# A change to a kernel

A Trainium2 kernel in raw Bass. Each change is traced through the code before it is run; then its result is given, and at the end why.

## The inputs

From the reference program:

~~~python
kernel_name = 'mk_decoder_preln_d1_seqx_r4_5e4649'
~~~

The reference program's inputs, by name, type and shape:

~~~text
x: float32 [4, 512, 512]
itok_BxS_13_99985: int32 [4, 512]
ctx_2048: float32 [4, 512, 512]
L0_attn_g_norm: float32 [512]
L0_attn_Wq: float32 [512, 2048]
L0_attn_Wkv: float32 [512, 256]
L0_attn_Wout: float32 [2048, 512]
L0_attn_g_out: float32 [512]
L0_ffn_w1: float32 [2048, 512]
L0_ffn_w2: float32 [512, 2048]
~~~

## The kernel

This version passes the check below. Parts that the changes do not touch are left out, as marked.

~~~python
import math
from contextlib import ExitStack
import numpy as np
import concourse.bass as bass
from concourse import mybir
F32 = mybir.dt.float32
F16 = mybir.dt.float16
BF16 = mybir.dt.bfloat16
I32 = mybir.dt.int32
U32 = mybir.dt.uint32
ALU = mybir.AluOpType
ACT = mybir.ActivationFunctionType
AX = mybir.AxisListType
RADD = bass.bass_isa.ReduceOp.add
P = 128
B, N, D = 4, 512, 512
HEADS, DH = 16, 128
DC = D // P
NT = N // P
TILES = B * NT
HID = 2048
# ... lines 22 to 24 left out
ROW = D + 2
EPS = 1e-5
WS = 64.0
# ... lines 28 to 30 left out
MAGIC = 1.5 * 2.0 ** 23
# ... lines 32 to 35 left out
def decoder_layer(nc, x, ids, ctx_w, g_norm, Wq, Wkv, Wout, g_out, w1, w2, out):
    stack = ExitStack()
    def sb(name, shape, dt):
        return stack.enter_context(nc.sbuf_tensor(name, shape, dt))
    def ps(name, shape, dt):
        return stack.enter_context(nc.psum_tensor(name, shape, dt))
    with stack:
# ... lines 43 to 47 left out
        X = sb("X", [P, TILES, ROW], F32)
# ... lines 49 to 51 left out
        WKV = sb("WKV", [P, 2 * DC * 2 * DH], F16)
# ... lines 53 to 60 left out
        SQL = sb("SQL", [P, N], F16)
        RN = sb("RN", [P, N], F32)
        QN = sb("QN", [P, N], F32)
        QT = sb("QT", [P, 2, 2 * N], F16)
# ... lines 65 to 72 left out
        identb = sb("identb", [P, P], BF16)
# ... lines 74 to 81 left out
        half4 = sb("half4", [P, NT], F32)
        tmp4 = sb("tmp4", [P, NT], F32)
        idi = sb("idi", [P, TILES], I32)
        tok = sb("tok", [P, TILES], I32)
        sc = RD
        scm = sb("scm", [P, E * TILES], BF16)
        posu = sb("posu", [P, TILES], U32)
        wsum = sb("wsum", [P, 2 * HEADS], F32)
# ... lines 90 to 96 stand in the diff
        HR = ST[:, 1536:2048].bitcast(F16)
        SO = ST[:, 0:1024].bitcast(F16).rearrange("p (a n) -> p a n", a=2)
        P32 = PW[:, 0:2048]
        PH = PW[:, 2048:4096].bitcast(BF16)
        PL = PW[:, 4096:6144].bitcast(F16)
        XHL = PW[:, 0:2048].bitcast(F16)
        STB = PW[:, 2048:4096]
        S = ps("S", [P, 4 * 512], F32)
        QB = ps("QB", [P, 512], F32)
        RB = ps("RB", [P, 512], F32)
        OB = ps("OB", [P, 512], F32)
        WB = ps("WB", [P, 512], F32)
        TB = [b[:, :].bitcast(F16) for b in (WB, QB, OB, RB)]
        def sems(*names):
            return [stack.enter_context(nc.semaphore(n)) for n in names]
        (x_in, g_in, ids_in, wa_in, wb_in, wo_conv, w_hi, w_lo) = sems(
            "x_in", "g_in", "ids_in", "wa_in", "wb_in", "wo_conv", "w_hi", "w_lo")
        wo_in = sems("wo_in0", "wo_in1")
        side_in = sems("side_in0", "side_in1")
        side_out = sems("side_out0", "side_out1")
        (side_used, side_a, side_b, side_hi, side_done, w_total, w_scale) = sems(
            "side_used", "side_a", "side_b", "side_hi", "side_done", "w_total", "w_scale")
        (ct_in, ht_in, w1t_in, w2t_in, x_sorted) = sems("ct_in", "ht_in", "w1t_in", "w2t_in", "x_sorted")
        (z_ps, silu, gu, gu_hi, gu_lo, gt_ps, gt, y_ps, mask, x3) = sems(
# ... lines 121 to 134 stand in the diff
            "stat", "mean_var", "rstd", "xg_c", "xg_ready", "xhi", "xlo", "xt_ps", "xt_ready")
        (k_ps, k_sq, k_sqh, k_sql, kss_ps, k_ln, k_rn, k_n, k_hi, k_lo, v_ps, v_hi, v_lo) = sems(
            "k_ps", "k_sq", "k_sqh", "k_sql", "kss_ps", "k_ln", "k_rn", "k_n", "k_hi", "k_lo", "v_ps",
            "v_hi", "v_lo")
        (q_ps, q_sq, q_sqh, q_sql, qss_ps, q_ln, q_rn, q_n, q_hi, q_lo) = sems(
            "q_ps", "q_sq", "q_sqh", "q_sql", "qss_ps", "q_ln", "q_rn", "q_n", "q_hi", "q_lo")
        s_ps = sems("s_ps0", "s_ps1")
        p_exp = sems("p_exp0", "p_exp1")
        p_hi = sems("p_hi0", "p_hi1")
        p_lo = sems("p_lo0", "p_lo1")
        (d_a, d_b, d_sum, d_hi, d_lo, den_ps, den_ln, den_r, o_ps, o_n, o_hi, o_lo) = sems(
            "d_a", "d_b", "d_sum", "d_hi", "d_lo", "den_ps", "den_ln", "den_r", "o_ps", "o_n", "o_hi",
            "o_lo")
        (out_ps, ostat, omv, orstd, out_read, og, x2, hstat, hmv, hrstd, h_f, h_hi, h_lo) = sems(
            "out_ps", "ostat", "omv", "orstd", "out_read", "og", "x2", "hstat", "hmv", "hrstd", "h_f",
            "h_hi", "h_lo")
        (row_out, h_out, xs_in) = sems("row_out", "h_out", "xs_in")
        def wq(s, c, h):
            return R1[:, bass.ds(s * DC * HEADS * DH + c * HEADS * DH + h * DH, DH)]
        def wkv(s, c, j):
            a = (s * DC + c) * 2 * DH + j * DH
            return WKV[:, a:a + DH]
        def xt(s, c):
            return XT[:, (s * DC + c) * N:(s * DC + c + 1) * N]
        def split_products(o, lh, ll, rh, rl, first, last):
            nc.tensor.matmul(o, lh, rh, start=first, stop=False)
            nc.tensor.matmul(o, lh, rl, start=False, stop=False)
            return nc.tensor.matmul(o, ll, rh, start=False, stop=last)
# ... lines 163 to 165 left out
        def heads(eng, b, begin, step):
            n0 = eng.snap(b * HEADS) if not isinstance(b, int) else b * HEADS
            begin(n0)
            step(n0, 0, 0, nxt=True, cur=True, prev=False, prev2=False)
            step(n0, 1, 1, nxt=True, cur=True, prev=True, prev2=False)
            step(n0, 2, 0, True, True, True, True)
            with eng.Fori(3, HEADS - 2, 2) as h:
                step(n0, h, 1, True, True, True, True)
                step(n0, h + 1, 0, True, True, True, True)
            step(n0, HEADS - 1, 1, False, True, True, True)
            step(n0, HEADS, 0, False, False, True, True)
            step(n0, HEADS + 1, 1, False, False, False, True)
        def pairs(eng, step):
            step(0, 0, True, False, False, False)
            step(1, 1, True, True, False, False)
            for j in range(2, 6):
                step(j, j % 2, True, True, True, False)
            with eng.Fori(6, 18, 2) as j:
                step(j, 0, True, True, True, True)
                step(j + 1, 1, True, True, True, True)
            step(18, 0, True, True, True, True)
# ... lines 187 to 204 stand in the diff
        W1T = R3[:, 0:8192].bitcast(BF16)
        W2T = R3[:, 8192:16384].bitcast(BF16)
        def side_count(b, h, par):
            return (HEADS + (b - 1) * (HEADS // 2) + 1) * 16 + h * 8 - 8 * par
        @block.sync
        def _(sp):
            def load_x(b):
                sp.dma_start(X[:, b * NT:(b + 1) * NT, 0:D],
                             x[b].rearrange("(t p) d -> p t d", p=P)).then_inc(x_in, 16)
            def load_wq(dst, g, sem):
                sp.dma_start(dst, Wq[:, g * 512:(g + 1) * 512].rearrange("(c p) n -> p c n", p=P)
                             ).then_inc(sem, 16)
            sta = ST[:, :].rearrange("p (c n) -> p c n", c=DC)
            stb = STB.rearrange("p (c n) -> p c n", c=DC)
            load_x(0)
            sp.dma_start(ST[:, 0:DC * 2 * DH].rearrange("p (c n) -> p c n", c=DC),
                         Wkv.rearrange("(c p) n -> p c n", p=P)).then_inc(wa_in, 16)
            sp.dma_start(GN[:, :], g_norm.partition_broadcast(P)).then_inc(g_in, 16)
            sp.dma_start(GO[:, :], g_out.partition_broadcast(P)).then_inc(g_in, 16)
            load_wq(stb, 0, wb_in)
            sp.dma_start(idi[:, :], ids.rearrange("b (t p) -> p (b t)", p=P),
                         allow_slow_non_contiguous=True).then_inc(ids_in, 16)
            for g in range(1, 4):
                sp.wait_ge(w_lo, g)
                load_wq(sta if g % 2 else stb, g, wa_in if g % 2 else wb_in)
            for b in range(1, B):
                sp.wait_ge(x_in, b * 16)
# ... lines 232 to 235 left out
            sp.wait_ge(w_lo, 5)
            def wout_and_sums(h2):
                for par in range(2):
                    h = h2 + par
                    sp.wait_ge(wo_conv, h - par)
                    sp.dma_start(ST[:, par * D:(par + 1) * D], Wout[bass.ds(h * DH, DH), :]
                                 ).then_inc(wo_in[par], 16)
                    sp.wait_ge(side_used, h * 2)
# ... lines 244 to 251 left out
            for b, src, dst, width in ((1, w1_p, w1_tern, D), (2, w2_p, w2t_p, D),
                                       (3, ctx_p, ctx_split, 2 * D)):
                sp.wait_ge(x2, b * NT)
                if b == 1:
                    sp.wait_ge(side_used, 2 * HEADS)
                def pieces(h2):
                    for par in range(2):
                        sp.wait_ge(side_done, (b - 1) * HEADS + h2)
                        sp.dma_start(XG[:, par, :], src[bass.ds(h2 + par, 1)].rearrange("a p n -> p (a n)")
                                     ).then_inc(side_in[par], 16)
                    for par in range(2):
                        sp.wait_ge(side_done, (b - 1) * HEADS + h2 + par + 1)
                        sp.dma_start(dst[bass.ds((h2 + par) * P, P), :],
# ... lines 265 to 267 left out
                with sp.Fori(2, HEADS - 1, 2) as h2:
                    pieces(h2)
            for par in range(2):
                sp.wait_ge(side_out[par], 3 * HEADS // 2 * 16)
            sp.wait_ge(q_ps, B * HEADS)
            for e in range(E):
                sp.dma_start_transpose(
                    R1[:, e * 4096:(e + 1) * 4096].rearrange("p (a f) -> p a f", f=F),
                    ctx_split[e * F:(e + 1) * F, :]).then_inc(ct_in, 16)
            sp.wait_ge(out_ps, TILES)
            sp.wait_ge(row_out, TILES * 16)
            sp.wait_ge(h_out, TILES * 16)
            for t in range(TILES):
                sp.dma_start_transpose(
                    R2[:, t * 1024:(t + 1) * 1024].rearrange("p (a f) -> p a f", f=P),
                    sorted_h[t * P:(t + 1) * P, :]).then_inc(ht_in, 16)
                if t == 0:
                    sp.dma_start(X[:, :, :], sorted_rows.rearrange("(t p) n -> p t n", p=P)
                                 ).then_inc(x_sorted, 16)
            w1t = R3[:, 0:8192].bitcast(BF16).rearrange("p (c h) -> p c h", c=DC)
# ... lines 288 to 293 stand in the diff
                for i in range(NT):
                    pe.wait_ge(xlo, b * NT + i + 1)
                    for s in range(2):
                        for c in range(DC):
                            last = nc.tensor.transpose(
                                TB[i][:, (s * DC + c) * P:(s * DC + c + 1) * P],
                                XHL[:, (i * 2 + s) * D + c * P:(i * 2 + s) * D + (c + 1) * P],
                                ident16[:, :])
                    last.then_inc(xt_ps, 1)
            def keys_values(b):
                pe.wait_ge(xt_ready, b * NT + NT)
                for c in range(DC):
                    last = split_products(WB[:, :], wkv(0, c, 0), wkv(1, c, 0), xt(0, c), xt(1, c),
                                          c == 0, c == DC - 1)
                last.then_inc(k_ps, 1)
                for t in range(NT):
                    for c in range(DC):
                        ts = slice(t * P, (t + 1) * P)
                        last = split_products(OB[:, ts], xt(0, c)[:, ts], xt(1, c)[:, ts],
                                              wkv(0, c, 1), wkv(1, c, 1), c == 0, c == DC - 1)
                last.then_inc(v_ps, 1)
                pe.wait_ge(k_sql, b + 1)
                nc.tensor.matmul(RB[:, :], onesb[:, :], SQH[:, :], start=True, stop=False)
                nc.tensor.matmul(RB[:, :], onesb[:, :], SQL[:, :], start=False, stop=True
                                 ).then_inc(kss_ps, 1)
            def query(n0, h):
                pe.wait_ge(q_n, n0 + h)
                for c in range(DC):
                    last = split_products(QB[:, :], wq(0, c, h), wq(1, c, h), xt(0, c), xt(1, c),
                                          c == 0, c == DC - 1)
                last.then_inc(q_ps, 1)
# ... lines 325 to 338 left out
            def step(n0, h, par, nxt, cur, prev, prev2):
                if nxt:
                    query(n0, h + 1)
                if cur:
                    pe.wait_ge(q_lo, n0 + h + 1)
                    for half in range(2):
                        pe.wait_ge(p_exp[half], n0 + h)
                        for j in (2 * half, 2 * half + 1):
                            js = slice(j * P, (j + 1) * P)
                            last = split_products(
                                S[:, j * 512:(j + 1) * 512], KT[:, j * P:(j + 1) * P],
                                KT[:, N + j * P:N + (j + 1) * P], QT[:, par, 0:N], QT[:, par, N:2 * N],
                                True, True)
                        last.then_inc(s_ps[half], 1)
                if nxt:
                    if prev2:
                        pe.wait_ge(den_ln, n0 + h - 1)
                    query_squares(n0, h + 1)
                if prev:
                    op = 1 - par
                    pe.wait_ge(o_n, n0 + h - 1)
                    for half in range(2):
                        pe.wait_ge(p_lo[half], n0 + h)
                        for j in (2 * half, 2 * half + 1):
                            a = op * 2048 + j * 512
                            last = split_products(
                                OB[:, :], V[:, j * P:(j + 1) * P], V[:, N + j * P:N + (j + 1) * P],
                                PH[:, a:a + 512], PL[:, a:a + 512], j == 0, j == 3)
                    last.then_inc(o_ps, 1)
                    pe.wait_ge(d_lo, n0 + h)
                    if nxt:
                        pe.wait_ge(q_ln, n0 + h + 2)
                    elif not cur:
                        pe.wait_ge(den_ln, n0 + h - 1)
                    else:
                        pe.wait_ge(den_ln, n0 + h - 1)
                    nc.tensor.matmul(RB[:, :], onesb[:, :], DSH[:, :], start=True, stop=False)
                    nc.tensor.matmul(RB[:, :], onesb[:, :], DSL[:, :], start=False, stop=True
                                     ).then_inc(den_ps, 1)
            def project(b, n0):
                for i in range(NT):
                    for h in range(HEADS):
# ... lines 381 to 386 left out
                        last = split_products(
                            S[:, i * 512:(i + 1) * 512], R3[:, a:a + P], R3[:, a + N:a + N + P],
                            R2[:, w:w + D], R2[:, w + D:w + 2 * D], h == 0, h == HEADS - 1)
                    last.then_inc(out_ps, 1)
# ... lines 391 to 411 left out
            def up(j, par):
# ... lines 413 to 416 left out
                for c in range(DC):
                    lhs = [R2[:, bass.ds(t * 1024 + (s_ * DC + c) * P, P)] for s_ in range(2)]
                    last = split_products(S[:, par * 512:(par + 1) * 512], lhs[0], lhs[1],
                                          expert_rows(e, 0, c), expert_rows(e, 1, c), c == 0, c == DC - 1)
                last.then_inc(z_ps, 1)
            def turn(j, par):
                bank = (WB, RB)[par]
                pe.wait_ge(gu_lo, j + 1)
                if not (isinstance(j, int) and j < 2):
                    pe.wait_ge(gt, j - 1)
                for f in range(F // P):
                    fs = slice(f * P, (f + 1) * P)
                    nc.tensor.transpose(bank[:, 0:256].bitcast(BF16)[:, fs], SQH[:, fs], identb[:, :])
                    last = nc.tensor.transpose(bank[:, 256:512].bitcast(F16)[:, fs], SQL[:, fs],
                                               ident16[:, :])
                last.then_inc(gt_ps, 1)
            def down(j, par):
                e = pe.value_load(table[0:1, bass.ds(j, 1)], min_val=0, max_val=E - 1)
                pe.wait_ge(gt, j + 1)
                if not (isinstance(j, int) and j < 2):
                    pe.wait_ge(x3, j - 1)
                for f in range(F // P):
                    fs = slice(f * P, (f + 1) * P)
                    last = split_products((QB, OB)[par][:, :], QT[:, par, 0:N].bitcast(BF16)[:, fs],
                                          QT[:, par, N:2 * N][:, fs], expert_rows(e, 0, f),
                                          expert_rows(e, 1, f), f == 0, f == F // P - 1)
                last.then_inc(y_ps, 1)
            def pair_step(j, par, z, t, y, f):
                if z:
                    up(j, par)
                if t:
                    turn(j - 1, 1 - par)
                if y:
                    down(j - 2, par)
# ... lines 451 to 508 stand in the diff
            def transposed(b):
                for i in range(NT):
                    act.wait_ge(xt_ps, b * NT + i + 1)
                    nc.scalar.activation(
                        XT[:, :].rearrange("p (s t) -> p s t", t=N)[:, :, i * P:(i + 1) * P],
                        TB[i].rearrange("p (s t) -> p s t", t=P), ACT.Copy).then_inc(xt_ready, 1)
            def keys_values(b):
                act.wait_ge(k_ps, b + 1)
                act.wait_ge(q_sql, b * HEADS)
                nc.scalar.activation(SQ[:, :], WB[:, :], ACT.Square, scale=1.0 / WS).then_inc(k_sq, 1)
                act.wait_ge(qss_ps, b * HEADS)
                nc.scalar.activation(SQH[:, :], WB[:, :], ACT.Square, scale=1.0 / WS).then_inc(k_sqh, 1)
                act.wait_ge(v_ps, b + 1)
                nc.scalar.activation(V[:, 0:N], OB[:, :], ACT.Copy).then_inc(v_hi, 1)
                act.wait_ge(kss_ps, b + 1)
                act.wait_ge(q_n, b * HEADS)
                nc.scalar.activation(RN[:, :], RB[:, :], ACT.Ln, bias=eps_k, scale=2.0 ** -HK
                                     ).then_inc(k_ln, 1)
                act.wait_ge(k_ln, b + 1)
                nc.scalar.activation(RN[:, :], RN[:, :], ACT.Exp, bias=off_k, scale=-0.5
                                     ).then_inc(k_rn, 1)
                act.wait_ge(k_n, b + 1)
                nc.scalar.activation(KT[:, 0:N], QN[:, :], ACT.Copy).then_inc(k_hi, 1)
            def square(n0, h):
                act.wait_ge(q_ps, n0 + h + 1)
                nc.scalar.activation(SQ[:, :], QB[:, :], ACT.Square, scale=16.0 / WS).then_inc(q_sq, 1)
                act.wait_ge(qss_ps, n0 + h)
                nc.scalar.activation(SQH[:, :], QB[:, :], ACT.Square, scale=16.0 / WS
                                     ).then_inc(q_sqh, 1)
            def query_norm(n0, h):
                act.wait_ge(qss_ps, n0 + h + 1)
                act.wait_ge(q_n, n0 + h)
                nc.scalar.activation(RN[:, :], RB[:, :], ACT.Ln, bias=eps_q, scale=2.0 ** -HQ
# ... lines 542 to 545 left out
            def query_high(n0, h, par):
                act.wait_ge(q_n, n0 + h + 1)
                nc.scalar.activation(QT[:, par, 0:N], QN[:, :], ACT.Copy).then_inc(q_hi, 1)
# ... lines 549 to 555 left out
            def step(n0, h, par, nxt, cur, prev, prev2):
                if prev:
                    act.wait_ge(d_sum, n0 + h)
                    act.wait_ge(den_ps, n0 + h - 1)
                    nc.scalar.activation(DSH[:, :], DS[:, :], ACT.Copy).then_inc(d_hi, 1)
                if prev2:
                    act.wait_ge(den_ps, n0 + h - 1)
                    act.wait_ge(o_n, n0 + h - 2)
                    nc.scalar.activation(RD[:, :], RB[:, :], ACT.Ln, bias=zero, scale=2.0 ** -HD
                                         ).then_inc(den_ln, 1)
                    act.wait_ge(den_ln, n0 + h - 1)
                    nc.scalar.activation(RD[:, :], RD[:, :], ACT.Exp, bias=off_d, scale=-1.0
                                         ).then_inc(den_r, 1)
                    act.wait_ge(o_n, n0 + h - 1)
                    nc.scalar.activation(R3[:, bass.ds((h - 2) * 2 * N, N)], ON[:, :], ACT.Copy
                                         ).then_inc(o_hi, 1)
                if nxt:
                    square(n0, h + 1)
                if cur:
                    for half in range(2):
                        act.wait_ge(s_ps[half], n0 + h + 1)
                        act.wait_ge(p_lo[half], n0 + h)
                        act.wait_ge(d_sum, n0 + h)
                        nc.scalar.activation(P32[:, half * 1024:(half + 1) * 1024],
                                             S[:, half * 1024:(half + 1) * 1024], ACT.Exp,
                                             bias=off_p).then_inc(p_exp[half], 1)
                        if half == 0 and nxt:
                            query_norm(n0, h + 1)
                if nxt:
                    query_high(n0, h + 1, 1 - par)
                if cur and isinstance(n0, int) and n0 == (B - 1) * HEADS:
                    act.wait_ge(side_in[par], side_count(B - 1, h, par))
                    act.wait_ge(side_out[par], side_count(B - 1, h, par) - 16 * (HEADS + 1))
                    nc.scalar.activation(SO[:, par, 0:D], XG[:, par, :], ACT.Copy, scale=WS
                                         ).then_inc(side_hi, 1)
            def outputs(b, tiles):
                for i in tiles:
# ... lines 593 to 595 left out
                    nc.scalar.activation(HR[:, 0:D], HF[:, :], ACT.Copy).then_inc(h_hi, 1)
# ... lines 597 to 615 left out
            nc.scalar.activation(WKV[:, 0:DC * 2 * DH], ST[:, 0:DC * 2 * DH], ACT.Copy, scale=WS
# ... lines 617 to 619 left out
            for g in range(4):
                act.wait_ge(wa_in if g % 2 else wb_in, 16 * (g // 2 + 1 + g % 2))
                nc.scalar.activation(
                    R1[:, 0:DC * HEADS * DH].rearrange("p (c n) -> p c n", c=DC)[:, :, g * 512:(g + 1) * 512],
                    (ST[:, :] if g % 2 else STB).rearrange("p (c n) -> p c n", c=DC),
                    ACT.Copy, scale=WS).then_inc(w_hi, 1)
            for b in range(B):
                sequence(b, b + 1 < B)
            def pair_step(j, par, z, t, y, f):
                if z:
                    act.wait_ge(z_ps, j + 1)
                    if not (isinstance(j, int) and j < 1):
                        act.wait_ge(gu, j)
                    nc.scalar.activation(QN[:, :], S[:, par * 512:(par + 1) * 512], ACT.Silu,
                                         scale=1.0 / WS).then_inc(silu, 1)
                    act.wait_ge(gu, j + 1)
                    if not (isinstance(j, int) and j < 1):
# ... lines 637 to 669 stand in the diff
            def link(ins):
                seq[0] += 1
                ins.then_inc(dve_seq, 1)
                dve.wait_ge(dve_seq, seq[0])
            def routing():
                idf, eid, tmp = sc[:, 0:16], sc[:, 16:32], sc[:, 32:48]
                dve.wait_ge(ids_in, 16)
                link(nc.vector.tensor_copy(idf, idi[:, :]))
                link(nc.vector.tensor_scalar(eid, idf, float(VOCAB // E), None, ALU.is_ge))
                for e in range(2, E):
                    link(nc.vector.tensor_scalar(tmp, idf, float(e * (VOCAB // E)), None, ALU.is_ge))
                    link(nc.vector.tensor_tensor(eid, eid, tmp, ALU.add))
                for e in range(E):
                    link(nc.vector.tensor_scalar(scm[:, e * TILES:(e + 1) * TILES], eid, float(e), None,
                                                 ALU.is_equal))
                nc.vector.tensor_copy(X[:, :, D:D + 1], eid.unsqueeze(2)).then_inc(counts, 1)
                dve.wait_ge(pool_seq, 1)
                nc.vector.tensor_copy(X[:, :, D + 1:D + 2].bitcast(I32), tok[:, :].unsqueeze(2)
# ... lines 688 to 690 left out
                link(nc.vector.tensor_copy(tot, QB[:, 64:128]))
                link(nc.vector.tensor_tensor_scan(sc[:, 192:256], sc[:, 256:320], tot, 0.0, ALU.mult,
                                                  ALU.add))
                first = sc[:, 192:256]
                link(nc.vector.tensor_tensor(first, first, tot, ALU.subtract))
                link(nc.vector.tensor_tensor(rank, QB[:, 0:64], first, ALU.add))
                link(nc.vector.tensor_tensor(rank, rank, scm[:, :], ALU.mult))
                link(nc.vector.tensor_reduce(tmp, rank.rearrange("p (e t) -> p t e", e=E), axis=AX.X,
                                             op=ALU.add))
# ... lines 700 to 716 left out
            def prepare(b):
                for i in range(NT):
# ... lines 719 to 721 left out
                    nc.vector.bn_stats(st6[:, 0:6], X[:, bass.ds(k, 1), 0:D]).then_inc(stat, 1)
# ... lines 723 to 726 left out
                for i in range(NT):
# ... lines 728 to 730 left out
                    nc.vector.tensor_scalar(XG[:, i % 2, :], X[:, bass.ds(k, 1), 0:D], mv[:, i, 0:1],
                                            rs[:, i:i + 1], ALU.subtract, ALU.mult).then_inc(xg_c, 1)
# ... lines 733 to 738 left out
            def low(b, i):
                dve.wait_ge(xhi, b * NT + i + 1)
                a = i * 2 * D
                nc.vector.tensor_tensor(XHL[:, a + D:a + 2 * D], XG[:, i % 2, :], XHL[:, a:a + D],
                                        ALU.subtract).then_inc(xlo, 1)
            def keys_values(b):
                dve.wait_ge(k_sqh, b + 1)
                nc.vector.tensor_tensor(SQL[:, :], SQ[:, :], SQH[:, :], ALU.subtract).then_inc(k_sql, 1)
# ... lines 747 to 755 left out
            def square_low(n0, h):
                dve.wait_ge(q_sqh, n0 + h + 1)
                nc.vector.tensor_tensor(SQL[:, :], SQ[:, :], SQH[:, :], ALU.subtract).then_inc(q_sql, 1)
            def query_norm(n0, h):
                dve.wait_ge(q_rn, n0 + h + 1)
                nc.vector.scalar_tensor_tensor(QN[:, :], QB[:, :], 4.0 * 16.0 / WS, RN[:, :], ALU.mult,
                                               ALU.mult).then_inc(q_n, 1)
# ... lines 763 to 770 left out
            def step(n0, h, par, nxt, cur, prev, prev2):
                if prev2:
                    dve.wait_ge(den_r, n0 + h - 1)
                    dve.wait_ge(o_ps, n0 + h - 1)
                    dve.wait_ge(o_lo, n0 + h - 2)
                    nc.vector.tensor_tensor(ON[:, :], OB[:, :], RD[:, :], ALU.mult).then_inc(o_n, 1)
                if prev:
                    dve.wait_ge(d_hi, n0 + h)
                    nc.vector.tensor_tensor(DSL[:, :], DS[:, :], DSH[:, :], ALU.subtract).then_inc(d_lo, 1)
                if nxt:
                    square_low(n0, h + 1)
                if prev2:
                    dve.wait_ge(o_hi, n0 + h - 1)
                    a = (h - 2) * 2 * N
                    nc.vector.tensor_tensor(R3[:, bass.ds(a + N, N)], ON[:, :], R3[:, bass.ds(a, N)],
                                            ALU.subtract).then_inc(o_lo, 1)
                if cur:
                    for half in range(2):
                        dve.wait_ge(p_exp[half], n0 + h + 1)
                        src = P32[:, half * 1024:(half + 1) * 1024]
                        if not (isinstance(h, int) and h < 2):
                            dve.wait_ge(o_ps, n0 + h - 1)
                        nc.vector.tensor_copy(PH[:, pcol(par, half)], src).then_inc(p_hi[half], 1)
                        dve.wait_ge(p_hi[half], n0 + h + 1)
                        nc.vector.tensor_tensor(PL[:, pcol(par, half)], src, PH[:, pcol(par, half)],
                                                ALU.subtract).then_inc(p_lo[half], 1)
                        if half == 0 and nxt:
                            query_norm(n0, h + 1)
                if nxt:
                    query_low(n0, h + 1, 1 - par)
                if cur:
                    side_work(n0 // HEADS, h, par)
            def side_work(b, h, par):
# ... lines 804 to 812 left out
                if b < 3:
# ... lines 814 to 817 left out
                    nc.vector.tensor_scalar(piece, piece, -1.0, MAGIC, ALU.max, ALU.add).then_inc(side_b, 1)
# ... lines 819 to 821 left out
                    nc.vector.tensor_scalar(SO[:, par, 0:D].bitcast(BF16), piece, MAGIC, None,
                                            ALU.subtract).then_inc(side_done, 1)
                else:
                    dve.wait_ge(side_hi, h + 1)
                    nc.vector.scalar_tensor_tensor(SO[:, par, D:2 * D], piece, WS, SO[:, par, 0:D],
                                                   ALU.mult, ALU.subtract).then_inc(side_done, 1)
            def weight_scales():
                dve.wait_ge(side_used, 2 * HEADS)
                nc.vector.tensor_reduce(wsc[:, 0:2], wsum[:, :].rearrange("p (w h) -> p w h", w=2), axis=AX.X,
                                        op=ALU.add).then_inc(w_scale, 1)
# ... lines 832 to 837 left out
            def outputs(b):
                for i in range(NT):
                    k = b * NT + i
                    src = S[:, i * 512:(i + 1) * 512]
                    row = X[:, bass.ds(k, 1), 0:D].rearrange("p a d -> p (a d)")
# ... lines 843 to 850 left out
                    nc.vector.tensor_tensor(OF, OF, GO[:, :], ALU.mult).then_inc(og, 1)
                    dve.wait_ge(og, k + 1)
                    nc.vector.tensor_tensor(row, row, OF, ALU.add).then_inc(x2, 1)
                    dve.wait_ge(x2, k + 1)
                    nc.vector.bn_stats(st6[:, 0:6], row).then_inc(hstat, 1)
# ... lines 856 to 878 left out
            nc.vector.scalar_tensor_tensor(
                WKV[:, DC * 2 * DH:2 * DC * 2 * DH], ST[:, 0:DC * 2 * DH], WS, WKV[:, 0:DC * 2 * DH],
                ALU.mult, ALU.subtract).then_inc(w_lo, 1)
            keys_values(0)
            for g in range(4):
# ... lines 884 to 887 left out
                nc.vector.scalar_tensor_tensor(
                    lo, (ST[:, :] if g % 2 else STB).rearrange("p (c n) -> p c n", c=DC), WS, hi,
                    ALU.mult, ALU.subtract).then_inc(w_lo, 1)
# ... lines 891 to 897 left out
            def prepare_tile(t):
                row = X[:, bass.ds(t, 1), 0:D].rearrange("p a d -> p (a d)")
# ... lines 900 to 908 left out
                nc.vector.tensor_scalar(fst[:, 1:2], fst[:, 0:1], EPS, None, ALU.max).then_inc(fclip, 1)
                dve.wait_ge(fclip, t + 1)
                nc.vector.reciprocal(fst[:, 2:3], fst[:, 1:2]).then_inc(fscale, 1)
                nc.vector.tensor_scalar(fs1[:, bass.ds(t, 1)], fst[:, 1:2], wsc[:, 6:7], None, ALU.mult
                                        ).then_inc(fscale, 1)
                dve.wait_ge(fscale, 2 * t + 2)
                nc.vector.tensor_scalar(fst[:, 3:4], fst[:, 2:3], 127.0, None, ALU.mult).then_inc(fclip2, 1)
                dve.wait_ge(fclip2, t + 1)
                nc.vector.tensor_scalar(xh, xh, fst[:, 3:4], MAGIC, ALU.mult, ALU.add).then_inc(fround, 1)
                dve.wait_ge(fround, t + 1)
                nc.vector.tensor_scalar(XQ[:, bass.ds(t * D, D)], xh, MAGIC, None, ALU.subtract
                                        ).then_inc(xq, 1)
                dve.wait_ge(xq, t + 1)
            def pair_step(j, par, z, t, y, f):
                if z:
                    dve.wait_ge(silu, j + 1)
                    if not (isinstance(j, int) and j < 1):
                        dve.wait_ge(gu_lo, j)
                    nc.vector.scalar_tensor_tensor(ON[:, :], S[:, par * 512:(par + 1) * 512], GS / WS,
                                                   QN[:, :], ALU.mult, ALU.mult).then_inc(gu, 1)
                if y:
                    tile = dve.value_load(table[0:1, bass.ds(j + 30, 1)], min_val=0, max_val=TILES - 1)
                    if not (isinstance(j, int) and j < 3):
                        dve.wait_ge(x3, j - 2)
                    nc.vector.tensor_scalar(
                        fst[:, 4:5], X[:, bass.ds(tile, 1), D:D + 1].rearrange("p a d -> p (a d)"),
                        pair_e[:, bass.ds(j - 2, 1)], 1.0 / (GS * WS), ALU.is_equal, ALU.mult
# ... lines 936 to 938 left out
                    row = X[:, bass.ds(tile, 1), 0:D].rearrange("p a d -> p (a d)")
                    nc.vector.scalar_tensor_tensor(row, (QB, OB)[par][:, :], fst[:, 4:5], row, ALU.mult,
                                                   ALU.add).then_inc(x3, 1)
                if f:
                    tile_stats(j - 6)
                if z:
                    dve.wait_ge(gu_hi, j + 1)
                    nc.vector.tensor_tensor(SQL[:, :], ON[:, :], SQH[:, :], ALU.subtract).then_inc(gu_lo, 1)
                if t:
                    dve.wait_ge(gt_ps, j)
                    nc.vector.tensor_copy(QT[:, 1 - par, :].bitcast(U32), (RB, WB)[par][:, :].bitcast(U32)
                                          ).then_inc(gt, 1)
                if f:
                    prepare_tile(j - 6)
            dve.wait_ge(x_sorted, 16)
# ... lines 954 to 1001 stand in the diff
            def link(ins):
                seq[0] += 1
                ins.then_inc(pool_seq, 1)
                pool.wait_ge(pool_seq, seq[0])
            nc.gpsimd.iota(tok[:, :], pattern=[[P, TILES]], base=0, channel_multiplier=1
                           ).then_inc(pool_seq, 1)
            pool.wait_ge(pool_seq, 1)
            for m in (ident16, identb):
# ... lines 1010 to 1015 left out
            for i, value in enumerate((1e-12 * 2.0 ** -HQ, 1e-12 * 2.0 ** -HK, -0.5 * HQ * LN2,
                                       -0.5 * HK * LN2, -HD * LN2, -SHIFT, 0.0, EPS)):
# ... lines 1018 to 1025 left out
            def input_rstd(b):
                pool.wait_ge(mean_var, (b + 1) * NT)
                link(nc.gpsimd.tensor_scalar(tmp4[:, :], mv[:, :, 1], 1.0 + EPS, EPS * EPS, ALU.mult,
                                             ALU.add))
                nc.gpsimd.tensor_tensor(rs[:, :], tmp4[:, :], half4[:, :], ALU.pow).then_inc(rstd, 1)
            def rstd_of(ready, count, var, eps, dst, done):
                pool.wait_ge(ready, count)
                link(nc.gpsimd.tensor_scalar(tmp4[:, 0:1], var, 1.0, eps, ALU.mult, ALU.add))
                nc.gpsimd.tensor_tensor(dst, tmp4[:, 0:1], half4[:, 0:1], ALU.pow).then_inc(done, 1)
            def add_exponentials(n):
# ... lines 1036 to 1038 left out
                nc.gpsimd.tensor_tensor(DS[:, :], blocks[0], blocks[1], ALU.add).then_inc(d_a, 1)
                pool.wait_ge(p_exp[1], n + 1)
                pool.wait_ge(d_a, n + 1)
                nc.gpsimd.tensor_tensor(DS[:, :], DS[:, :], blocks[2], ALU.add).then_inc(d_b, 1)
                pool.wait_ge(d_b, n + 1)
                nc.gpsimd.tensor_tensor(DS[:, :], DS[:, :], blocks[3], ALU.add).then_inc(d_sum, 1)
# ... lines 1045 to 1053 left out
            for b in range(B):
# ... lines 1055 to 1061 left out
                if b == 0:
                    pool.wait_ge(w_scale, 1)
                    nc.gpsimd.partition_all_reduce(wsc[:, 2:4], wsc[:, 0:2], P, RADD).then_inc(w_total, 1)
                if b + 1 < B:
                    input_rstd(b + 1)
                for i in range(NT):
# ... lines 1068 to 1073 left out
                    nc.gpsimd.indirect_dma_start(sorted_rows, at, X[:, k, :], None).then_inc(row_out, 16)
# ... lines 1075 to 1077 left out
            with pool.Fori(0, TILES) as t:
                pool.wait_ge(fmv, t + 1)
                nc.gpsimd.tensor_tensor(tmp4[:, 0:1], mvo[:, 1:2], cst[:, 7:8], ALU.add).then_inc(fvar, 1)
# ... lines 1081 to 1083 left out
            for t in range(TILES):
                pool.wait_ge(x4, t + 1)
                at = bass.IndirectOffsetOnAxis(ap=posu[:, t:t + 1], axis=0)
                nc.gpsimd.indirect_dma_start(out.rearrange("b n d -> (b n) d"), at, X[:, t, 0:D], None
                                             ).then_inc(x_out, 16)
            pool.wait_ge(x_out, TILES * 16)
# ... lines 1090 to 1105 left out
~~~

## The check

Each version is built for the chip and then run in the instruction-level simulator with its race detector on. The run must end, and the outputs must be finite and agree with the reference within bounds. A version can fail by a data race, a semaphore race, a deadlock, NaN or inf, wrong values, a read of memory that it has not written, or a refusal by the build. The simulator fills memory that was never written with NaN and refuses most reads of bytes that still belong to an earlier tile.

## Change 1, to the kernel above

~~~diff
--- before.py
+++ after.py
@@ -90,7 +90,6 @@
         wsc = sb("wsc", [P, 8], F32)
         pair_e = sb("pair_e", [P, PAIRS], F32)
         fs1 = sb("fs1", [P, TILES], F32)
-        fin = sb("fin", [P, 2], F32)
         fst = sb("fst", [P, 16], F32)
         table = sb("table", [P, 2 * 32], I32)
         HF = ST[:, 1024:1536]
@@ -121,14 +120,11 @@
             "z_ps", "silu", "gu", "gu_hi", "gu_lo", "gt_ps", "gt", "y_ps", "mask", "x3")
         (fstat, fmv, frstd, fx, fmax, fclip, fscale, fround, xq) = sems(
             "fstat", "fmv", "frstd", "fx", "fmax", "fclip", "fscale", "fround", "xq")
-        (fin_set,) = sems("fin_set")
         (fclip2, hid_step, fvar) = sems("fclip2", "hid_step", "fvar")
-        (xqt_ps, xqt, hid_max, hid_clip, hid_scale, hid_round, hq, y2_ps, x4, x_out) = sems(
-            "xqt_ps", "xqt", "hid_max", "hid_clip", "hid_scale", "hid_round", "hq", "y2_ps", "x4", "x_out")
+        (xqt, hid_max, hid_clip, hid_scale, hid_round, hq, hqt, y2_ps, x4, x_out) = sems(
+            "xqt", "hid_max", "hid_clip", "hid_scale", "hid_round", "hq", "hqt", "y2_ps", "x4", "x_out")
         hid_ps = sems("hid_ps0", "hid_ps1")
         gelu = sems("gelu0", "gelu1")
-        hqt_ps = sems("hqt_ps0", "hqt_ps1")
-        hqt = sems("hqt0", "hqt1")
         (consts, pool_seq, dve_seq, counts, rank_ps, pos_ready) = sems(
             "consts", "pool_seq", "dve_seq", "counts", "rank_ps", "pos_ready")
         (stat, mean_var, rstd, xg_c, xg_ready, xhi, xlo, xt_ps, xt_ready) = sems(
@@ -187,18 +183,8 @@
             step(19, 1, False, True, True, True)
             step(20, 0, False, False, True, True)
             step(21, 1, False, False, False, True)
-        def tiles(eng, step):
-            step(-1, 1, True, False, False)
-            step(0, 0, True, True, False)
-            step(1, 1, True, True, True)
-            step(2, 0, True, True, True)
-            with eng.Fori(3, TILES - 2, 2) as t:
-                step(t, 1, True, True, True)
-                step(t + 1, 0, True, True, True)
-            step(TILES - 1, 1, False, True, True)
-            step(TILES, 0, False, False, True)
         XQ = PW[:, 2048:6144].bitcast(BF16)
-        XQT = QT[:, :, 0:D].bitcast(BF16)
+        XQT = WKV[:, :].bitcast(BF16).rearrange("p (a n) -> p a n", a=4)
         H32 = (PW[:, 0:2048], ST[:, :])
         HIDQ = XT[:, :].bitcast(BF16).rearrange("p (a n) -> p a n", a=2)
         HQT = R1[:, 0:4096].bitcast(BF16).rearrange("p (a n) -> p a n", a=2)
@@ -288,6 +274,22 @@
             w2t = R3[:, 8192:16384].bitcast(BF16).rearrange("p (c h) -> p c h", c=HID // P)
             sp.dma_start_transpose(w1t, w1_tern).then_inc(w1t_in, 16)
             sp.dma_start_transpose(w2t, w2_tern).then_inc(w2t_in, 16)
+            def turn_input(t):
+                sp.wait_ge(xq, t + 1)
+                if t >= 4:
+                    sp.wait_ge(hid_ps[1], t - 3)
+                sp.dma_start_transpose(XQT[:, t % 4, :].rearrange("p (c n) -> p c n", c=DC),
+                                       XQ[:, t * D:(t + 1) * D]).then_inc(xqt, 16)
+            for t in range(4):
+                turn_input(t)
+            for t in range(TILES):
+                sp.wait_ge(hq, t + 1)
+                if t >= 2:
+                    sp.wait_ge(y2_ps, t - 1)
+                sp.dma_start_transpose(HQT[:, t % 2, :].rearrange("p (j n) -> p j n", j=HID // P),
+                                       HIDQ[:, t % 2, :]).then_inc(hqt, 16)
+                if t + 4 < TILES:
+                    turn_input(t + 4)
         @block.tensor
         def _(pe):
             def transposes(b):
@@ -451,58 +453,35 @@
             pe.wait_ge(ct_in, E * 16)
             pe.wait_ge(ht_in, TILES * 16)
             pairs(pe, pair_step)
-            def turn_input(t, par):
-                if not (isinstance(t, int) and t < 1):
-                    pe.wait_ge(xqt, t)
-                pe.wait_ge(xq, t + 1)
-                for c in range(DC):
-                    last = nc.tensor.transpose(
-                        QB[:, 0:256].bitcast(BF16)[:, c * P:(c + 1) * P],
-                        XQ[:, bass.ds(t * D + c * P, P)], identb[:, :])
-                last.then_inc(xqt_ps, 1)
-            def hidden(t, par):
-                pe.wait_ge(xqt, t + 1)
+            def hidden(t):
+                pe.wait_ge(xqt, (t + 1) * 16)
                 for half in range(2):
-                    if not (isinstance(t, int) and t < 1):
+                    if t >= 1:
                         pe.wait_ge(gelu[half], t)
                     for j in (2 * half, 2 * half + 1):
                         for c in range(DC):
                             a = c * HID + j * 512
                             last = nc.tensor.matmul(
-                                S[:, j * 512:(j + 1) * 512], XQT[:, par, c * P:(c + 1) * P],
+                                S[:, j * 512:(j + 1) * 512], XQT[:, t % 4, c * P:(c + 1) * P],
                                 W1T[:, a:a + 512], start=c == 0, stop=c == DC - 1)
                     last.then_inc(hid_ps[half], 1)
-            def turn_hidden(t, par):
-                pe.wait_ge(hq, t + 1)
-                for half, bank in enumerate((WB, RB)):
-                    if not (isinstance(t, int) and t < 1):
-                        pe.wait_ge(hqt[half], t)
-                    for j in range(8):
-                        a = half * 1024 + j * P
-                        last = nc.tensor.transpose(bank[:, :].bitcast(BF16)[:, j * P:(j + 1) * P],
-                                                   HIDQ[:, par, a:a + P], identb[:, :])
-                    last.then_inc(hqt_ps[half], 1)
-            def output(t, par):
-                if not (isinstance(t, int) and t < 1):
-                    pe.wait_ge(x4, t)
-                for half in range(2):
-                    pe.wait_ge(hqt[half], t + 1)
-                    for j in range(half * 8, half * 8 + 8):
-                        last = nc.tensor.matmul(OB[:, :], HQT[:, par, j * P:(j + 1) * P],
-                                                W2T[:, j * D:(j + 1) * D], start=j == 0, stop=j == 15)
+            def output(t):
+                pe.wait_ge(hqt, (t + 1) * 16)
+                if t >= 2:
+                    pe.wait_ge(x4, t - 1)
+                for j in range(HID // P):
+                    last = nc.tensor.matmul((OB, QB)[t % 2][:, :], HQT[:, t % 2, j * P:(j + 1) * P],
+                                            W2T[:, j * D:(j + 1) * D], start=j == 0, stop=j == HID // P - 1)
                 last.then_inc(y2_ps, 1)
-            def tile_step(t, par, ahead, cur, prev):
-                if ahead:
-                    turn_input(t + 1, 1 - par)
-                if cur:
-                    hidden(t, par)
-                if prev:
-                    turn_hidden(t - 1, 1 - par)
-                    output(t - 1, 1 - par)
             pe.wait_ge(w1t_in, 16)
             pe.wait_ge(w2t_in, 16)
             pe.wait_ge(x3, PAIRS)
-            tiles(pe, tile_step)
+            for t in range(TILES):
+                hidden(t)
+                if t >= 2:
+                    output(t - 2)
+            output(TILES - 2)
+            output(TILES - 1)
         @block.scalar
         def _(act):
             eps_q, eps_k, off_q, off_k, off_d, off_p, zero = (cst[:, i:i + 1] for i in range(7))
@@ -637,33 +616,16 @@
                         act.wait_ge(gt_ps, j)
                     nc.scalar.activation(SQH[:, :], ON[:, :], ACT.Copy).then_inc(gu_hi, 1)
             pairs(act, pair_step)
-            def tile_step(t, par, ahead, cur, prev):
-                if ahead:
-                    if not (isinstance(t, int) and t < 1):
-                        act.wait_ge(gelu[1], t)
-                    nc.scalar.activation(fin[:, 1 - par:2 - par], fs1[:, bass.ds(t + 1, 1)], ACT.Copy
-                                         ).then_inc(fin_set, 1)
-                    act.wait_ge(xqt_ps, t + 2)
-                    if not (isinstance(t, int) and t < 1):
-                        act.wait_ge(hid_ps[1], t)
-                    nc.scalar.activation(XQT[:, 1 - par, :], QB[:, 0:256].bitcast(BF16), ACT.Copy
-                                         ).then_inc(xqt, 1)
-                if cur:
-                    act.wait_ge(fin_set, t + 1)
-                    for half in range(2):
-                        act.wait_ge(hid_ps[half], t + 1)
-                        if not (isinstance(t, int) and t < 2):
-                            act.wait_ge(hq, t - 1)
-                        nc.scalar.activation(H32[par][:, half * 1024:(half + 1) * 1024],
-                                             S[:, half * 1024:(half + 1) * 1024], ACT.Gelu,
-                                             scale=fin[:, par:par + 1]).then_inc(gelu[half], 1)
-                if prev:
-                    act.wait_ge(hqt_ps[0], t)
-                    if not (isinstance(t, int) and t < 3):
-                        act.wait_ge(y2_ps, t - 2)
-                    nc.scalar.activation(HQT[:, 1 - par, 0:1024], WB[:, :].bitcast(BF16), ACT.Copy
-                                         ).then_inc(hqt[0], 1)
-            tiles(act, tile_step)
+            for t in range(TILES):
+                for half in range(2):
+                    act.wait_ge(hid_ps[half], t + 1)
+                    if t == 0:
+                        act.wait_ge(fscale, 2 * TILES)
+                    if t >= 2:
+                        act.wait_ge(hq, t - 1)
+                    nc.scalar.activation(H32[t % 2][:, half * 1024:(half + 1) * 1024],
+                                         S[:, half * 1024:(half + 1) * 1024], ACT.Gelu,
+                                         scale=fs1[:, t:t + 1]).then_inc(gelu[half], 1)
         @block.vector
         def _(dve):
             seq = [0]
@@ -954,48 +916,48 @@
             dve.wait_ge(h_lo, TILES)
             link(nc.vector.tensor_copy(posu[:, :].unsqueeze(2), X[:, :, D + 1:D + 2].bitcast(U32)))
             pairs(dve, pair_step)
-            def tile_step(t, par, ahead, cur, prev):
-                if cur:
-                    for half in range(2):
-                        dve.wait_ge(gelu[half], t + 1)
-                        if half == 0 and not (isinstance(t, int) and t < 1):
-                            dve.wait_ge(hid_clip, t)
-                        nc.vector.tensor_reduce(fst[:, half:half + 1],
-                                                H32[par][:, half * 1024:(half + 1) * 1024], axis=AX.X,
-                                                op=ALU.max, apply_absolute_value=True).then_inc(hid_max, 1)
-                    dve.wait_ge(hid_max, 2 * t + 2)
-                    if not (isinstance(t, int) and t < 2):
-                        dve.wait_ge(x4, t - 1)
-                    c = fst[:, 6 + par:7 + par]
-                    nc.vector.tensor_scalar(c, fst[:, 0:1], fst[:, 1:2], EPS, ALU.max, ALU.max
-                                            ).then_inc(hid_clip, 1)
-                    dve.wait_ge(hid_clip, t + 1)
-                    nc.vector.reciprocal(fst[:, 2:3], c).then_inc(hid_scale, 1)
-                    dve.wait_ge(hid_scale, 2 * t + 1)
-                    nc.vector.tensor_scalar(fst[:, 3:4], fst[:, 2:3], 127.0, None, ALU.mult
-                                            ).then_inc(hid_scale, 1)
-                    dve.wait_ge(hid_scale, 2 * t + 2)
-                    nc.vector.tensor_scalar(fst[:, 8 + par:9 + par], c, wsc[:, 7:8], None, ALU.mult
-                                            ).then_inc(hid_step, 1)
-                    nc.vector.tensor_scalar(H32[par], H32[par], fst[:, 3:4], MAGIC, ALU.mult, ALU.add
-                                            ).then_inc(hid_round, 1)
-                    dve.wait_ge(hid_round, t + 1)
-                    if not (isinstance(t, int) and t < 2):
-                        dve.wait_ge(hqt_ps[1], t - 1)
-                    nc.vector.tensor_scalar(HIDQ[:, par, :], H32[par], MAGIC, None, ALU.subtract
-                                            ).then_inc(hq, 1)
-                if prev:
-                    dve.wait_ge(hqt_ps[1], t)
-                    if not (isinstance(t, int) and t < 3):
-                        dve.wait_ge(y2_ps, t - 2)
-                    nc.vector.tensor_copy(HQT[:, 1 - par, 1024:2048].bitcast(U32), RB[:, :].bitcast(U32)
-                                          ).then_inc(hqt[1], 1)
-                    row = X[:, bass.ds(t - 1, 1), 0:D].rearrange("p a d -> p (a d)")
-                    dve.wait_ge(y2_ps, t)
-                    dve.wait_ge(hid_step, t)
-                    nc.vector.scalar_tensor_tensor(row, OB[:, :], fst[:, 9 - par:10 - par], row, ALU.mult,
-                                                   ALU.add).then_inc(x4, 1)
-            tiles(dve, tile_step)
+            def quantize_hidden(t):
+                par = t % 2
+                for half in range(2):
+                    dve.wait_ge(gelu[half], t + 1)
+                    if half == 0 and t >= 1:
+                        dve.wait_ge(hid_clip, t)
+                    nc.vector.tensor_reduce(fst[:, half:half + 1],
+                                            H32[par][:, half * 1024:(half + 1) * 1024], axis=AX.X,
+                                            op=ALU.max, apply_absolute_value=True).then_inc(hid_max, 1)
+                dve.wait_ge(hid_max, 2 * t + 2)
+                if t >= 3:
+                    dve.wait_ge(x4, t - 2)
+                c = fst[:, 6 + t % 3:7 + t % 3]
+                nc.vector.tensor_scalar(c, fst[:, 0:1], fst[:, 1:2], EPS, ALU.max, ALU.max
+                                        ).then_inc(hid_clip, 1)
+                dve.wait_ge(hid_clip, t + 1)
+                nc.vector.reciprocal(fst[:, 2:3], c).then_inc(hid_scale, 1)
+                dve.wait_ge(hid_scale, 2 * t + 1)
+                nc.vector.tensor_scalar(fst[:, 3:4], fst[:, 2:3], 127.0, None, ALU.mult
+                                        ).then_inc(hid_scale, 1)
+                dve.wait_ge(hid_scale, 2 * t + 2)
+                nc.vector.tensor_scalar(fst[:, 9 + t % 3:10 + t % 3], c, wsc[:, 7:8], None, ALU.mult
+                                        ).then_inc(hid_step, 1)
+                nc.vector.tensor_scalar(H32[par], H32[par], fst[:, 3:4], MAGIC, ALU.mult, ALU.add
+                                        ).then_inc(hid_round, 1)
+                dve.wait_ge(hid_round, t + 1)
+                if t >= 2:
+                    dve.wait_ge(hqt, (t - 1) * 16)
+                nc.vector.tensor_scalar(HIDQ[:, par, :], H32[par], MAGIC, None, ALU.subtract
+                                        ).then_inc(hq, 1)
+            def residual(t):
+                row = X[:, t:t + 1, 0:D].rearrange("p a d -> p (a d)")
+                dve.wait_ge(y2_ps, t + 1)
+                dve.wait_ge(hid_step, t + 1)
+                nc.vector.scalar_tensor_tensor(row, (OB, QB)[t % 2][:, :], fst[:, 9 + t % 3:10 + t % 3], row,
+                                               ALU.mult, ALU.add).then_inc(x4, 1)
+            for t in range(TILES):
+                quantize_hidden(t)
+                if t >= 2:
+                    residual(t - 2)
+            residual(TILES - 2)
+            residual(TILES - 1)
         @block.gpsimd
         def _(pool):
             seq = [1]
~~~

### Trace

1. The diff, hunk by hunk.
- `fin` and semaphore `fin_set` go. `xqt_ps`, `hqt_ps` and the `hqt` pair go, and one semaphore `hqt` replaces the pair.
- Helper `tiles` goes. `XQT` moves from `QT` to `WKV` viewed as four slots.
- SP gains DMA transposes XQ to XQT (on `xqt`) and HIDQ to HQT (on `hqt`).
- PE drops both on-chip turns. `hidden` and `output` are unrolled, and output alternates OB and QB.
- ACT drops the copies and `fin`. GELU scales by `fs1[:, t:t+1]` after `fscale`.
- DVE splits into `quantize_hidden` and `residual`, with `fst` columns rotating by 3 and residual two tiles late.

2. Shapes. `WKV` has 2*4*2*128 = 2048 F16 columns, so four slots of 512 bf16, each [128, 4, 128]. The source `XQ[:, t*D:(t+1)*D]` is [128, 512] bf16. The view `(c n)` has the same layout as the passing transposes of `sorted_h`, and `hidden` reads `c * P:(c + 1) * P` as the stationary operand, which matches. HIDQ slots are 2048 wide, and HQT is [128, 16, 128]. The Trainium skill states that a DMA transpose needs a 2-byte dtype, an SBUF destination and an issue from SP or ACT; all hold. Both new streams are on SP, so no second transposing stream exists in the printed lines. No new allocation is made.

3. Old contents of the new destinations. WKV was read by PE in `keys_values`. The first write follows `xq >= 1`, which comes after the pair phase has begun, long after PE's `k_ps` and `v_ps` were consumed by later stages. HQT lies on R1[:, 0:4096], which holds expert 0's rows for `down`. Its first write needs `hq >= 1`, behind `gelu`, `hid_ps` and PE's `pe.wait_ge(x3, PAIRS)`. Both are ordered.

4. Slot reuse of XQT. For t=4 SP waits `hid_ps[1] >= 1`, so hidden(0) has finished reading slot 0. For t=15 it waits for 12, so hidden(11), the last reader of slot 3, is done. HQT: at t=2 SP waits `y2_ps >= 1`, so output(0) is done; at t=15 it waits for 14, output(13). These close.

5. Banks. `output(t)` with t>=2 waits `x4 >= t-1`, so residual(t-2) has read the same bank. QB and OB were last read by the pair residual, covered by `x3 >= PAIRS`. S is protected by `gelu[half] >= t`. H32 reuse at t=2 waits `hq >= 1`, meaning quantize(0) finished with H32[0]. No bank conflict follows.

6. `fst`. c uses columns 6..8 and the step uses 9..11, within 16. Writing column 9 at t=3 follows `x4 >= 1`, so residual(0) has read it. The step is awaited by `hid_step >= t+1`. GELU's scale comes from `fs1`, written by `prepare_tile` with two `fscale` increments per tile, so 32 at TILES=16; ACT waits 2*TILES once and keeps that observation. This replaces the `fin` relay.

7. Deadlock? SP at trip t waits `hq >= t+1`, then for `y2_ps >= t-1`. At t=2: hq 3 needs hidden(2), whose input was turned in the four leading calls; y2_ps 1 needs hqt 16, from trip 0. At t=4: hidden(4) needs turn_input(4), issued at the end of trip 0. At t=15: output(13) follows hidden(15), whose turn_input was issued at trip 11. DVE quantize(t) waits for the transpose of t-2, issued at SP trip t-2. Nothing circles.

8. Is the `xqt` wait tied to its own DMA? The increments are `.then_inc(xqt, 16)` on every transpose. The leading loop runs `turn_input(0)`..`turn_input(3)`: each waits only `xq >= t+1`, a DVE count on source data. No line between them waits for an earlier transpose to land. DMA 0, 1, 2 and 3 may be in flight together on one semaphore. PE then waits `xqt >= 16` for t=0. The Trainium skill says a DMA's 16 is made of per-engine increments, that completion is not FIFO per issuing engine, and that two DMAs in flight sharing a semaphore can let an earlier threshold be met by the later DMA's increments. For instance 15 from DMA 0 and 1 from DMA 1 meet 16 while part of slot 0 is missing.

9. Could another line order them? PE waits `x3 >= PAIRS` before hidden(0), but x3 comes from DVE, and DVE's pair code waits on nothing from `xqt`. `prepare_tile(1)` follows `prepare_tile(0)` on DVE without any dependence on the transpose of tile 0, since XQ has a separate region per tile. So by the time of hidden(0), several transposes may be unfinished. The suspicion stands for thresholds 16, 32 and 48; only 64 is unambiguous if turn_input(4) has not been issued. Turn_input(4) is gated by `hid_ps[1] >= 1`, which rests on that same ambiguous wait.

10. The same question for `hqt`. Transposes 0 and 1 are issued after hq 1 and hq 2. quantize_hidden(1) has no hqt wait, because its wait begins at `t >= 2`. So DMA 1 may be issued with DMA 0 unfinished, and PE's `hqt >= 16` and DVE's `hqt >= (t-1)*16` can both be met by mixed increments. From t=2 `y2_ps` bounds the flight to two, which still leaves two on one semaphore.

11. Contrast in the unchanged lines: `load_x(b)` is preceded by `sp.wait_ge(x_in, b * 16)`; `wo_in` and `side_out` are split by parity, and so is `side_in` in `pieces`; `ht_in` and `ct_in` are awaited only at their totals. The new code alone among printed lines takes intermediate thresholds on a shared semaphore with several DMAs in flight.

12. Weighing. Layouts, slot reuse, banks and liveness close. The unresolved fault is the intermediate wait on `xqt`, met first at hidden(0), then `hqt` at output(0). A consequential data race on XQT is possible, but the ambiguous wait itself comes first. Values may well be right in a run where transposes land in order, so the forecast rests on the race detector reporting the semaphore: a semaphore race. Some chance of a pass remains if same-queue DMAs are treated as ordered.

Verdict before the run: it fails with a semaphore race (chance of passing: 17 in 100).

### Result

The version failed with a semaphore race.

~~~text
SemaphoreRace: PE (I-5194) waits for semaphore $148 xqt >= 16, which can be met by SP (I-307) (incremented it to 16) and also by SP (I-313) (incremented it to 64): on hardware the wait may pass after either.
~~~

## Trying a fix

Step 8 found this fault: `xqt >= 16` is `hidden(0)`'s wait; I-307 at 16 and I-313 at 64 match transposes 0 and 3. Steps 9 and 10 hold too. Each destination slot needs its own semaphore: four for `xqt`, two for `hqt`, preserving the early issues.

~~~diff
--- before.py
+++ after.py
@@ -122,6 +122,8 @@
             "fstat", "fmv", "frstd", "fx", "fmax", "fclip", "fscale", "fround", "xq")
         (fclip2, hid_step, fvar) = sems("fclip2", "hid_step", "fvar")
-        (xqt, hid_max, hid_clip, hid_scale, hid_round, hq, hqt, y2_ps, x4, x_out) = sems(
-            "xqt", "hid_max", "hid_clip", "hid_scale", "hid_round", "hq", "hqt", "y2_ps", "x4", "x_out")
+        (hid_max, hid_clip, hid_scale, hid_round, hq, y2_ps, x4, x_out) = sems(
+            "hid_max", "hid_clip", "hid_scale", "hid_round", "hq", "y2_ps", "x4", "x_out")
+        xqt = sems("xqt0", "xqt1", "xqt2", "xqt3")
+        hqt = sems("hqt0", "hqt1")
         hid_ps = sems("hid_ps0", "hid_ps1")
         gelu = sems("gelu0", "gelu1")
@@ -280,5 +282,5 @@
                     sp.wait_ge(hid_ps[1], t - 3)
                 sp.dma_start_transpose(XQT[:, t % 4, :].rearrange("p (c n) -> p c n", c=DC),
-                                       XQ[:, t * D:(t + 1) * D]).then_inc(xqt, 16)
+                                       XQ[:, t * D:(t + 1) * D]).then_inc(xqt[t % 4], 16)
             for t in range(4):
                 turn_input(t)
@@ -288,5 +290,5 @@
                     sp.wait_ge(y2_ps, t - 1)
                 sp.dma_start_transpose(HQT[:, t % 2, :].rearrange("p (j n) -> p j n", j=HID // P),
-                                       HIDQ[:, t % 2, :]).then_inc(hqt, 16)
+                                       HIDQ[:, t % 2, :]).then_inc(hqt[t % 2], 16)
                 if t + 4 < TILES:
                     turn_input(t + 4)
@@ -455,5 +457,5 @@
             pairs(pe, pair_step)
             def hidden(t):
-                pe.wait_ge(xqt, (t + 1) * 16)
+                pe.wait_ge(xqt[t % 4], (t // 4 + 1) * 16)
                 for half in range(2):
                     if t >= 1:
@@ -467,5 +469,5 @@
                     last.then_inc(hid_ps[half], 1)
             def output(t):
-                pe.wait_ge(hqt, (t + 1) * 16)
+                pe.wait_ge(hqt[t % 2], (t // 2 + 1) * 16)
                 if t >= 2:
                     pe.wait_ge(x4, t - 1)
@@ -944,5 +946,5 @@
                 dve.wait_ge(hid_round, t + 1)
                 if t >= 2:
-                    dve.wait_ge(hqt, (t - 1) * 16)
+                    dve.wait_ge(hqt[t % 2], t // 2 * 16)
                 nc.vector.tensor_scalar(HIDQ[:, par, :], H32[par], MAGIC, None, ALU.subtract
                                         ).then_inc(hq, 1)
~~~

Each `xqt` slot is incremented again only after `hid_ps[1]` shows that PE passed its wait. For `hqt`, `y2_ps` orders the next increment after PE's wait and `hq` orders it after DVE's. Six semaphores replace two, still below the seven that the change removed or merged. The main risks are a miscounted threshold and a hidden fault in the SBUF-to-SBUF transposes or reused storage. Those paths close on paper, so a pass is likely. Chance of passing: 80 in 100.

The patched version passed the check.

The pass confirms that one semaphore per slot cures the race in the simulator; the patched version was not run on a chip. SP keeps its waits and the order of its issues. The `hqt` hunk was never run alone. The try miscounts the old semaphores: the change removed or merged six, not seven, namely `fin_set`, `xqt_ps`, the `hqt_ps` pair and the `hqt` pair. Seven is reached only with `xqt`, which it kept. The first cause says that "Steps 9 and 10 hold too"; step 10's bound of two transposes in flight does not hold in the failing version, because `y2_ps >= 1` rests on the ambiguous `hqt >= 16`.

## Why change 1 failed

A wait below the total of a DMA semaphore shows that the transfers it counts have landed only if every later DMA on that semaphore is ordered after the wait, or after the landing of those transfers. The Trainium skill's page on DMA gives the reason: a DMA's 16 is a sum of per-engine completions. On a chip PE could therefore read a partly written `XQT` slot; that harm was not run here.

Before the change ACT wrote `XQT` and raised `xqt` by 1 per copy.

The trace in hindsight. Step 8 decided it: four transposes on `xqt`, with a wait at 16 that mixed increments can meet.

Two details do not hold on the printed code. In step 6, ACT's wait for `fscale` stands inside the loop over `half`, so it is issued twice at t = 0, not once, without harm. In step 10, `y2_ps` does not bound the flight to two: transposes 0 and 1 may both be unfinished when transpose 2 is issued. Some steps leaned on left-out lines, among them step 9 on the start of `prepare_tile`, and step 11 on the `load_x(b)` call, since only its wait is printed.

Step 10's second fault, the same pattern on `hqt`, is not named by the message and was not run alone. In the patched version trip 2 on `hqt[0]` follows `hq >= 3`, which comes after DVE's wait at 16, and `y2_ps >= 1`, which comes after PE's. The pass bears out the conclusions of steps 2 to 7 for the simulator.

To carry over. When an on-chip copy counted by 1 becomes a stream of DMAs on one semaphore, check for every intermediate wait whether a later DMA on that semaphore can be issued both before that wait has passed and before the transfers that it counts have landed. `load_x` shows the second kind of order: the printed `sp.wait_ge(x_in, b * 16)` waits for the earlier loads to land.
